# A change to a kernel

A Trainium2 kernel in raw Bass. Each change is traced through the code before it is run; then its result is given, and at the end why.

## The inputs

From the reference program:

~~~python
kernel_name = 'mk_xattn_ffn_d1_seqx_r4_336b1c'
~~~

The reference program's inputs, by name, type and shape:

~~~text
x: float32 [8, 256, 256]
ctx_1024: float32 [8, 256, 256]
L0_xattn_W_q: float32 [256, 256]
L0_xattn_W_k: float32 [256, 256]
L0_xattn_W_v: float32 [256, 256]
L0_xattn_b_v: float32 [256]
L0_xattn_W_o: float32 [256, 256]
L0_xattn_b_o: float32 [256]
L0_ffn_wg: float32 [256, 8]
L0_ffn_w1: float32 [8, 256, 1024]
L0_ffn_b1: float32 [8, 1024]
L0_ffn_w2: float32 [8, 1024, 256]
L0_ffn_b2: float32 [8, 256]
~~~

## The kernel

This version passes the check below. Parts that the changes do not touch are left out, as marked.

~~~python
import struct
from contextlib import ExitStack
import concourse.bass as bass
from concourse import mybir
P = 128
F32 = mybir.dt.float32
F32R = mybir.dt.float32r
BF16 = mybir.dt.bfloat16
I32 = mybir.dt.int32
U32 = mybir.dt.uint32
ALU = mybir.AluOpType
ACT = mybir.ActivationFunctionType
AX_X = mybir.AxisListType.X
HEADS = 16
HD = 16
HPG = 4
# ... lines 17 to 24 left out
EXPERTS = 8
TOPK = 2
BUFS = 3
# ... lines 28 to 35 left out
def attention(nc, sem, sb, persist, x, ctx_in, Wq, Wk, Wv, bv, Wo, bo, wg, w1, b1, w2, b2, xn_rows, out):
    B, S, D = x.shape
    x_all, ident, dl_all, expert_all, ps = (persist[k] for k in ("x_all", "ident", "dl_all", "expert_all", "ps"))
    raw1, raw2, b1_sb, b2_bc = (persist[k] for k in ("raw1", "raw2", "b1_sb", "b2_bc"))
    tri, onesb, in_slot, eq = (persist[k] for k in ("tri", "onesb", "in_slot", "eq"))
    iota_e, iota_s, iota_g, iota_k, iota_p = (persist[k] for k in ("iota_e", "iota_s", "iota_g", "iota_k", "iota_p"))
    started = persist["started"]
    weights_loaded, biases_loaded = persist["weights_loaded"], persist["biases_loaded"]
# ... lines 44 to 46 left out
    bank = [ps[:, 2, :], ps[:, 6, :]]
    first_bank = [ps[:, 3, :], ps[:, 4, :], ps[:, 5, :]]
    w_raw = sb("w_raw", [P, 4, 2, D], F32)
    w_hi = sb("w_hi", [P, 4, 2, D], F32R)
    w_lo = sb("w_lo", [P, 4, 2, D], F32R)
# ... lines 52 to 64 left out
    st2 = sb("st2", [P, 2, 6], F32)
    mv2 = sb("mv2", [P, 2, 2], F32)
    ve2 = sb("ve2", [P, 2, 2], F32)
    rs2 = sb("rs2", [P, 2, 2], F32)
    xT_hi = sb("xT_hi", [P, 2, S], F32R)
    xT_lo = sb("xT_lo", [P, 2, S], F32R)
    cT_hi = sb("cT_hi", [P, 2, S], F32R)
    cT_lo = sb("cT_lo", [P, 2, S], F32R)
    q_part = {c: sb(f"q_{c}", [P, 2, S], BF16) for c in "hml"}
# ... lines 74 to 81 stand in the diff
    nmT = sb("nmT", [2 * HEADS, S], BF16)
    PT = [sb(f"PT{g}", [P, HPG * (S + P)], F32) for g in range(2)]
    OT = sb("OT", [P, GROUPS, S], F32)
    rec = sb("rec", [P, 2, HEADS], F32)
    attn = sb("attn", [P, 2, HEADS, HD], F32)
    aT_hi = sb("aT_hi", [P, 2, S], F32R)
    aT_lo = sb("aT_lo", [P, 2, S], F32R)
    x2n = sb("x2n", [P, 2, D], F32)
    x2T = sb("x2T", [P, 2, S], F32)
    TILES = 2 * B
    EARLY = TILES - 2
    SLOTS = TOPK * TILES
# ... lines 94 to 96 left out
    base = sb("base", [P, EXPERTS, TOPK, EARLY], F32)
# ... lines 98 to 108 left out
    const_tmp, const_ready, ones_ready, v_padded = sem("const_tmp"), sem("const_ready"), sem("ones_ready"), sem("v_padded")
    w_hi_ready, w_lo_ready = sem("w_hi_ready"), sem("w_lo_ready")
    ln1_stats, ln1_pow, xn_ready, xbo_ready = sem("ln1_stats"), sem("ln1_pow"), sem("xn_ready"), sem("xbo_ready")
# ... lines 112 to 119 left out
    q_zeroed = [sem(f"q_zeroed{b}") for b in range(BUFS)]
    k_filled = [sem(f"k_filled{b}") for b in range(BUFS)]
    a_done, max_done, nm_ready, nmT_done, nmT_ready = (sem(n) for n in ("a_done", "max_done", "nm_ready", "nmT_done", "nmT_ready"))
    b_done, exp_done, mask_done, av_done, ot_ready = (sem(n) for n in ("b_done", "exp_done", "mask_done", "av_done", "ot_ready"))
    ott_done, rec_ready, norm_done = sem("ott_done"), sem("rec_ready"), sem("norm_done")
# ... lines 125 to 131 stand in the diff
    in_tile = [free[:, n * TOPK * EARLY * SLOTS:(n + 1) * TOPK * EARLY * SLOTS].rearrange("p (k t g) -> p k t g", k=TOPK, g=SLOTS) for n in range(2)]
    early_count = ps[:, 0, 0:EXPERTS * TOPK * EARLY].rearrange("p (n t) -> p n t", t=EARLY)
    late_count = ps[:, 0, EXPERTS * TOPK * EARLY:EXPERTS * TOPK * TILES].rearrange("p (n t) -> p n t", t=2)
# ... lines 135 to 141 stand in the diff
    def proj_part(s):
        return s + 2 < B
    def max_part(s):
        return -1 <= s < B - 1
    def score_part(s):
        return 0 <= s < B
# ... lines 148 to 164 left out
    with block:
        @block.sync
        def _(sp):
# ... lines 168 to 200 left out
            def step(s):
                to = (s + 2) % BUFS
                if s + 4 < B:
                    sp.wait_ge(cT_lo_ready, s + 3)
                    load_context(s + 4)
                if proj_part(s):
                    if s + 2 >= BUFS:
                        sp.wait_ge(b_done, GROUPS * s)
                    for row in (stack_keys, stack_queries) if s < 0 else (stack_queries, stack_keys):
                        row(s, to)
                if out_part(s):
                    sp.wait_ge(x2n_ready, 2 * s)
                    sp.dma_start(xn_tiles[s - 1], x2n[:, :, :]).then_inc(x2n_stored, 16)
                    sp.dma_start(out_tiles[s - 1], x_all[:, bass.ds(2 * (s - 1), 2), :]).then_inc(x2_stored, 16)
# ... lines 215 to 221 stand in the diff
        def _(pool):
            pool.memset(ident[:, :], 1.0).then_inc(const_tmp, 1)
            pool.wait_ge(const_tmp, 1)
            pool.affine_select(ident[:, :], ident[:, :], [[-1, P]], ALU.is_equal, 0.0, base=0, channel_multiplier=1).then_inc(const_ready, 1)
# ... lines 226 to 229 left out
            def fill_keys(b):
                pool.memset(Ks[b][:, :, :].rearrange("p h t -> p (h t)").bitcast(F32), ONES).then_inc(k_filled[b], 1)
            def zero_queries(b):
                pool.memset(Qs[b][:, :, :].rearrange("p h t -> p (h t)").bitcast(F32), 0.0).then_inc(q_zeroed[b], 1)
# ... lines 234 to 241 left out
            def mask_constants():
                pool.memset(identb[:, :], 1.0).then_inc(const_tmp, 1)
                pool.memset(mask0[:, :, :], 0.0).then_inc(const_tmp, 1)
                pool.memset(mask1[:, :, :], 0.0).then_inc(const_tmp, 1)
                pool.wait_ge(const_tmp, 4)
                pool.affine_select(identb[:, :], identb[:, :], [[-1, P]], ALU.is_equal, 0.0, base=0, channel_multiplier=1).then_inc(const_ready, 1)
                pool.affine_select(mask1[:, :, :], mask1[:, :, :], [[0, 2], [-1, P]], ALU.is_gt, MASKED, base=0, channel_multiplier=1).then_inc(const_ready, 1)
                pool.affine_select(mask0[:, :, :], mask0[:, :, :], [[0, HPG], [-1, P]], ALU.is_gt, MASKED, base=0, channel_multiplier=1).then_inc(const_tmp, 1)
                pool.wait_ge(const_tmp, 5)
                pool.memset(mask0[0:1, :, 0:1], 0.0).then_inc(const_ready, 1)
            def routing_constants():
                exact = dict(allow_small_or_imprecise_dtypes=True)
                pool.memset(tri[:, :], 1.0).then_inc(const_tmp, 1)
                pool.memset(onesb[:, :], 1.0).then_inc(const_tmp, 1)
                pool.memset(carry[:, :, :, :], 1.0).then_inc(const_tmp, 1)
                pool.iota(iota_e[:, :], [[1, EXPERTS]], base=0, channel_multiplier=0, **exact).then_inc(const_tmp, 1)
                pool.iota(iota_s[:, :], [[1, P]], base=0, channel_multiplier=0, **exact).then_inc(const_tmp, 1)
                pool.iota(iota_g[:, :], [[1, iota_g.shape[1]]], base=0, channel_multiplier=0, **exact).then_inc(const_tmp, 1)
                pool.iota(iota_k[:, :], [[0, TOPK], [P, TILES]], base=P, channel_multiplier=0, **exact).then_inc(const_tmp, 1)
                pool.iota(iota_p[:, :], [[1, 1]], base=0, channel_multiplier=1, **exact).then_inc(const_tmp, 1)
                pool.wait_ge(const_tmp, 8)
                pool.affine_select(tri[:, :], tri[:, :], [[1, P]], ALU.is_gt, 0.0, base=0, channel_multiplier=-1).then_inc(const_tmp, 1)
                pool.memset(carry[:, :, :, 0:1], 0.0).then_inc(const_tmp, 1)
            def powers(n, stats, mv, ve, rs, done):
                wait_alone(pool, started, stats, 4 * n + 4)
                pool.tensor_scalar(ve[:, 0, :], mv[:, :, 1], EPS, None, ALU.add).then_inc(done, 1)
                pool.tensor_scalar(ve[:, 1, :], mv[:, :, 0], -1.0, None, ALU.mult).then_inc(done, 1)
                wait_alone(pool, started, done, 4 * n + 2)
# ... lines 270 to 279 stand in the diff
                pool.wait_ge(xn_ready, 2 * (n + 1))
                if first(n, 1):
                    pool.wait_ge(small_loaded, 48)
                xs = x_all[:, bass.ds(2 * n, 2), :]
                pool.tensor_tensor(xs, xs, bo_bc[:, :].unsqueeze(1).broadcast_to([P, 2, D]), ALU.add).then_inc(xbo_ready, 1)
            def mask(s, g):
                wait_alone(pool, started, exp_done, GROUPS * s + g + 1)
                p0 = PT[g % 2][:, 0:HPG * S].rearrange("p (h i) -> p h i", h=HPG)
                p1 = PT[g % 2][:, HPG * S:].rearrange("p (h i) -> p h i", h=HPG)
                pool.affine_select(p0[:, :, 0:1], p0[:, :, 0:1], [[0, HPG], [0, 1]], ALU.is_ge, 0.0, base=0, channel_multiplier=-1)
                pool.affine_select(p0[:, :, 1:P], p0[:, :, 1:P], [[0, HPG], [1, P - 1]], ALU.is_gt, 0.0, base=1, channel_multiplier=-1).then_inc(mask_done, 1)
                pool.affine_select(p1, p1, [[0, HPG], [1, P]], ALU.is_gt, 0.0, base=0, channel_multiplier=-1).then_inc(mask_done, 1)
            def split_context(s):
# ... lines 293 to 295 left out
                pool.tensor_tensor(cT_lo[:, :, :].rearrange("p a b -> p (a b)"), c_sb[s % 2][:, :, :].rearrange("p a b -> p (a b)"),
                                   cT_hi[:, :, :].rearrange("p a b -> p (a b)").bitcast(F32), ALU.subtract).then_inc(cT_lo_ready, 1)
# ... lines 298 to 301 left out
            def step(s):
# ... lines 303 to 305 left out
                    add_bias(s + 2)
                if score_part(s):
                    mask(s, 0)
# ... lines 309 to 317 stand in the diff
                    split_queries(s)
                    split_keys(s)
                if score_part(s):
                    mask(s, 2)
                if s + 3 < B:
# ... lines 323 to 346 left out
        def _(act):
# ... lines 348 to 408 left out
            def normalise_x2(s):
                act.wait_ge(ln2_pow, 4 * s)
                act.wait_ge(x2n_stored, 16 * s)
                normalise(x2n, s - 1, rs2, x2n_ready)
            def copy_x2(s):
                act.wait_ge(x2t_done, s)
                round_bank(x2T, bank[1]).then_inc(x2T_ready, 1)
            def early_rows():
# ... lines 417 to 422 stand in the diff
                    act.wait_ge(max_stacked, 16 * (s + 1))
                act.activation(nmT[:, :], bank[1][0:2 * HEADS, 0:S], ACT.Copy).then_inc(nmT_ready, 1)
                wait_alone(act, started, nmT_ready, s + 2)
                act.dma_start(Qs[(s + 1) % BUFS][ROWS:ROWS + 2, :, :], nmT[:, :]).then_inc(max_stacked, 16)
            def step(s):
                if B - 3 < s < B:
# ... lines 429 to 439 left out
                        exp(s, 3)
                    if out_part(s):
# ... lines 442 to 449 stand in the diff
                        round_context(s)
                    if out_part(s):
                        round_attention(s)
                    if s == B:
# ... lines 454 to 505 left out
        def _(dve):
# ... lines 507 to 514 left out
            def split_weights(n):
                dve.wait_ge(w_hi_ready, WEIGHT_ORDER.index(n) + 1)
                dve.tensor_tensor(weight(n, w_lo), weight(n, w_raw), weight(n, w_hi).bitcast(F32), ALU.subtract).then_inc(w_lo_ready, 1)
# ... lines 518 to 562 left out
            def add_output(s):
                x2 = x_all[:, bass.ds(2 * (s - 1), 2), :]
                dve.wait_ge(op_done, s)
                dve.wait_ge(xbo_ready, s)
                dve.tensor_tensor(x2, bank[1].rearrange("p (t m) -> p t m", t=2), x2, ALU.add).then_inc(x2_ready, 1)
                wait_alone(dve, started, x2_ready, s)
                norm_stats(x2, st2, mv2, ln2_stats, s - 1)
# ... lines 570 to 583 left out
            def split_maxima(s):
# ... lines 585 to 589 left out
                dve.tensor_tensor(nm_s[:, :, 1, :], nm[:, :, :], nm_s[:, :, 0, :], ALU.subtract).then_inc(nm_ready, 1)
            def split_x(s):
                split_lo(xT_lo, xT_hi, bank[0], xT_hi_ready, s + 3, xT_lo_ready)
# ... lines 593 to 597 left out
            def early_onehot():
                dve.wait_ge(top_used, 3 * (B - 1))
                dve.tensor_tensor(onehot[:, :, :, :], expert_all[:, :, 0:EARLY].unsqueeze(1).broadcast_to([P, EXPERTS, TOPK, EARLY]),
                                  iota_e[:, :].unsqueeze(2).unsqueeze(3).broadcast_to([P, EXPERTS, TOPK, EARLY]), ALU.is_equal).then_inc(onehot_ready, 1)
# ... lines 602 to 617 stand in the diff
                                  iota_g[:, :].unsqueeze(1).unsqueeze(1).broadcast_to([P, TOPK, EARLY, SLOTS]), ALU.is_equal).then_inc(eq_ready, 1)
            def early_slots(k, n):
                cols = slice(n * EARLY // 2, (n + 1) * EARLY // 2)
                dve.tensor_tensor(in_slot[:, k, cols, :], spart[:, k, cols].unsqueeze(2).broadcast_to([P, EARLY // 2, P]),
                                  iota_s[:, :].unsqueeze(1).broadcast_to([P, EARLY // 2, P]), ALU.is_equal).then_inc(in_slot_ready, 1)
# ... lines 623 to 632 left out
            def step(s):
# ... lines 634 to 655 left out
                elif s == B:
                    early_onehot()
                    normalise(s, 0)
                    normalise(s, 1)
# ... lines 660 to 667 stand in the diff
                    logits(s)
                elif s == 0:
                    maxima(s, 0)
# ... lines 671 to 676 left out
                    split_weights(3)
                    dve.memset(x2n[:, :, :], 0.0).then_inc(x2n_stored, 16)
# ... lines 679 to 741 left out
        def _(pe):
# ... lines 743 to 760 left out
            def b_scores(s, g):
# ... lines 762 to 770 left out
                for hh in range(HPG):
                    h = HPG * g + hh
                    last = pe.matmul(prob_score[:, HPG * S + hh * P:HPG * S + (hh + 1) * P], Ks[s % BUFS][:, h, P:S], Qs[s % BUFS][:, h, P:S],
                                     start=True, stop=True)
                last.then_inc(b_done, 1)
            def values(s, g):
# ... lines 777 to 783 left out
                for hh in range(HPG):
# ... lines 785 to 787 left out
                    last = pe.matmul(out[:, P:S], V[s % 2][:, 1, h, :], PT[g % 2][:, HPG * S + hh * P:HPG * S + (hh + 1) * P],
                                     start=False, stop=True)
                last.then_inc(av_done, 1)
            def turn_values(s, t):
                if t == 0:
                    pe.wait_ge(ot_ready, 2 * s)
                    if not (s > B - 1):
# ... lines 795 to 799 left out
                for g in range(GROUPS):
                    last = pe.transpose(bank[1 - t][:, g * P:(g + 1) * P], OT[:, g, t * P:(t + 1) * P], ident[:, :])
                last.then_inc(ott_done, 1)
            def turn(to, tile, done):
                for k in range(2):
# ... lines 805 to 810 stand in the diff
                    pe.wait_ge(norm_done, 2 * s)
                elif s == 0:
                    pe.wait_ge(q_rest_ready, 2)
# ... lines 814 to 817 left out
                turn(bank[0], lambda t: xn[:, t, :], tx_done)
            def turn_attention(s):
                pe.wait_ge(norm_done, 2 * s)
                turn(bank[1], lambda t: attn[:, t].rearrange("p h d -> p (h d)"), at_done)
            def turn_x2(s):
                pe.wait_ge(x2n_ready, 2 * s)
                if proj_part(s):
                    pe.wait_ge(q_rest_ready, s + 3)
                turn(bank[1], lambda t: x2n[:, t, :], x2t_done)
            def turn_maxima(s):
# ... lines 828 to 832 left out
                for t in range(2):
                    last = pe.matmul(bank[1][0:2 * HEADS, t * P:(t + 1) * P], nm_s[:, t].rearrange("p a h -> p (a h)"), identb[:, :],
                                     start=True, stop=True)
                last.then_inc(nmT_done, 1)
            def project_turned(to, n, hi, lo, done):
                for f in range(2):
                    m = 0
                    for k in range(2):
                        for w, a in ((w_hi, hi), (w_lo, hi), (w_hi, lo)):
                            m += 1
                            last = pe.matmul(to[:, f * S:(f + 1) * S], w[:, n, k, f * P:(f + 1) * P], a[:, k, :],
                                             start=(m == 1), stop=(m == 6))
                last.then_inc(done, 1)
            def project(to, n, hi, lo, done):
                for t in range(2):
                    m = 0
                    for k in range(2):
                        for a, w in ((hi, w_hi), (lo, w_hi), (hi, w_lo)):
                            m += 1
                            last = pe.matmul(to[:, t * D:(t + 1) * D], a[:, k, t * P:(t + 1) * P], w[:, n, k, :],
# ... lines 853 to 873 left out
                project(values_bank(s), 2, cT_hi, cT_lo, v_done)
            def outputs(s):
                pe.wait_ge(aT_lo_ready, s)
# ... lines 877 to 882 stand in the diff
                    pe.wait_ge(small_loaded, 48)
                if proj_part(s):
                    pe.wait_ge(k_rest_ready, s + 3)
                elif max_part(s):
                    pe.wait_ge(v_ready, s + 2)
                for t in range(2):
                    for k in range(2):
                        last = pe.matmul(bank[0][:, t * EXPERTS:(t + 1) * EXPERTS], x2T[:, k, t * P:(t + 1) * P],
                                         wg_sb[:, k, :], start=(k == 0), stop=(k == 1))
                last.then_inc(rt_done, 1)
            def early_counts():
                pe.wait_ge(onehot_ready, 1)
                pe.wait_ge(max_done, UNITS * B)
# ... lines 896 to 898 left out
                pe.wait_ge(onehot_ready, 2)
                pe.matmul(early_count[:, :, 1:EARLY], onesb[:, :], sums[:, :, 0:EARLY - 1], start=False, stop=True, skip_group_check=True)
                for t in range(2):
# ... lines 902 to 909 stand in the diff
                        last = pe.matmul(ps[:, 1, k * SLOTS:(k + 1) * SLOTS], in_slot[:, k, t, :], in_tile[which][:, k, t, :],
                                         start=(k == 0 and t == 0 and which == 0), stop=True, skip_group_check=True)
                if k == 1 and n == 1:
                    last.then_inc(early_done, 1)
            def step(s):
                if s == B:
# ... lines 916 to 927 stand in the diff
                    a_scores(s, 0)
                    queries(s)
                    b_scores(s, 0)
# ... lines 931 to 1049 left out
            turn_x(0)
            a_scores(-1, 5)
            turn_maxima(-1)
# ... lines 1053 to 1059 stand in the diff
    assert CAP == TOPK * T // E
    ST = CAP // P
    SLOTS = E * ST
    ident, dl_all, expert_all, ps = (persist[k] for k in ("ident", "dl_all", "expert_all", "ps"))
    raw1, raw2, b1_sb, b2_bc = (persist[k] for k in ("raw1", "raw2", "b1_sb", "b2_bc"))
    tri, onesb, in_slot, eq = (persist[k] for k in ("tri", "onesb", "in_slot", "eq"))
    iota_e, iota_s, iota_g, iota_k, iota_p = (persist[k] for k in ("iota_e", "iota_s", "iota_g", "iota_k", "iota_p"))
    weights_loaded, biases_loaded, started = (persist[k] for k in ("weights_loaded", "biases_loaded", "started"))
    onehot = sb("late_onehot", [P, E, TOPK, 2], BF16)
    base = sb("late_base", [P, E, TOPK, 2], F32)
# ... lines 1070 to 1073 left out
    in_tile = [sb(f"late_in_tile{n}", [P, TOPK, 2, SLOTS], BF16) for n in range(2)]
    empty = sb("empty", [P, SLOTS], F32)
    second = sb("second", [P, SLOTS], F32)
    row = sb("row", [P, SLOTS], F32)
    adj = sb("adj", [P, SLOTS], F32)
    ratio = sb("ratio", [P, TILES], F32)
    den = sb("den", [P, TILES], F32)
    gates = sb("gates", [P, TOPK, TILES], F32)
    part = sb("part", [P, 3, KT], BF16)
    rest = sb("rest", [P, 2, KT], F32)
    in_gate = sb("in_gate", [P, KT, 3, SLOTS], BF16)
    slot_gate = sb("slot_gate", [P, SLOTS], F32)
    gather_idx = sb("gather_idx", [P, SLOTS], I32)
# ... lines 1087 to 1096 stand in the diff
    hr = [sb(f"hr{c}", [P, CAP], F32) for c in range(2)]
    h_hi = [sb(f"h_hi{c}", [P, CAP], F32R) for c in range(4)]
    h_lo = [sb(f"h_lo{c}", [P, CAP], F32R) for c in range(4)]
    Yb = sb("Yb", [P, ST, D], F32)
    Y = [sb(f"Y{q}", [P, ST, D], F32) for q in range(2)]
    counted, placed_a, placed_b, table_done = sem("counted"), sem("placed_a"), sem("placed_b"), sem("table_done")
    placed_k, ratio_ready = sem("placed_k"), sem("ratio_ready")
    gate_parts, in_gate_ready, gate_table_done, slot_gate_ready = (sem(n) for n in ("gate_parts", "in_gate_ready", "gate_table_done", "slot_gate_ready"))
    biased = sem("biased")
    gidx_ready, sidx_ready = sem("gidx_ready"), sem("sidx_ready")
# ... lines 1107 to 1113 stand in the diff
    xt_bank = ps[:, 0:2, :]
    h_bank = [ps[:, 2, :], ps[:, 3, :], ps[:, 4, :], ps[:, 7, :]]
    y_bank = [ps[:, 5, :], ps[:, 6, :]]
    last_bank = [ps[:, 5, 0:D], ps[:, 6, 0:D], ps[:, 0, 0:D], ps[:, 1, 0:D]]
    def half_of(small, spare, e, c):
# ... lines 1119 to 1121 left out
    def h_hi_of(e, c):
        return half_of(h_hi, w1_hi[0], e, c)
# ... lines 1124 to 1138 left out
    with block:
# ... lines 1140 to 1157 left out
        def _(pool):
# ... lines 1159 to 1176 left out
            tiles = iota_k[:, :].rearrange("p (k t) -> p k t", k=TOPK)[:, :, EARLY:].unsqueeze(3).broadcast_to([P, TOPK, 2, SLOTS])
# ... lines 1178 to 1185 left out
        def _(act):
            act.activation(ratio[:, :], dl_all[:, :], ACT.Exp).then_inc(ratio_ready, 1)
            def split_weights(e, q, it):
                act.wait_ge(weights_loaded[q], 32 * (it + 1))
                if not (isinstance(e, int) and e < 2):
                    act.wait_ge(f2_part, C * (e - 1))
                for k in range(2):
                    act.activation(w1_hi[q][:, k], raw1[q][:, k], ACT.Copy).then_inc(wh_ready, 1)
                for k in range(2):
                    act.activation(w2_hi[q][:, 4 * k:4 * k + 4], raw2[q][:, 4 * k:4 * k + 4], ACT.Copy).then_inc(wh_ready, 1)
# ... lines 1196 to 1201 left out
            def step(e, q, it):
                act.wait_ge(biases_loaded[q], 32 * (it + 1))
                for c in range(C):
                    act.wait_ge(h_done, C * e + c + 1)
                    if c >= 2:
                        act.wait_ge(hl_ready, C * e + c - 1)
                    elif not (isinstance(e, int) and e < 1):
                        act.wait_ge(hl_ready, C * e + c - 1)
                    act.activation(hr[c % 2][:, :], h_bank[c % 4], ACT.Relu, bias=b1_sb[q][:, c:c + 1]).then_inc(hr_ready, 1)
                    if c == 1 and not static(e, E - 1):
                        split_weights(e + 1, 1 - q, it + q)
                if not static(e, E - 1):
                    turn_rows(e + 1, 1 - q)
# ... lines 1215 to 1221 stand in the diff
        def _(dve):
            chain = [0]
            def then(ins):
# ... lines 1225 to 1227 left out
            queue = expert_all[:, :, EARLY:]
            then(dve.tensor_tensor(onehot[:, :, :, :], queue.unsqueeze(1).broadcast_to([P, E, TOPK, 2]),
                                   iota_e[:, :].unsqueeze(2).unsqueeze(3).broadcast_to([P, E, TOPK, 2]), ALU.is_equal))
# ... lines 1231 to 1235 left out
            then(dve.tensor_scalar(c3[:, :, :], pos[:, :, :], float(P), None, ALU.is_ge))
            for n in range(2, ST):
                then(dve.scalar_tensor_tensor(c3[:, :, :], pos[:, :, :], float(n * P), c3[:, :, :], ALU.is_ge, ALU.add))
            then(dve.scalar_tensor_tensor(grp[:, :, :], queue, float(ST), c3[:, :, :], ALU.mult, ALU.add))
            dve.tensor_tensor(eq[:, :, EARLY:, :], grp[:, :, :].unsqueeze(3).broadcast_to([P, TOPK, 2, SLOTS]),
                              iota_g[:, :].unsqueeze(1).unsqueeze(1).broadcast_to([P, TOPK, 2, SLOTS]), ALU.is_equal).then_inc(placed_b, 1)
            then(dve.scalar_tensor_tensor(spart[:, :, :], c3[:, :, :], -float(P), pos[:, :, :], ALU.mult, ALU.add))
            dve.tensor_tensor(in_slot[:, :, EARLY:, :], spart[:, :, :].unsqueeze(3).broadcast_to([P, TOPK, 2, P]),
                              iota_s[:, :].unsqueeze(1).unsqueeze(1).broadcast_to([P, TOPK, 2, P]), ALU.is_equal).then_inc(placed_b, 1)
            dve.wait_ge(table_done, 1)
# ... lines 1246 to 1253 stand in the diff
                dve.wait_ge(wh_ready, 4 * e + n + 1)
                if n < 2:
                    dve.tensor_tensor(w1_lo[q][:, n], raw1[q][:, n], w1_hi[q][:, n].bitcast(F32), ALU.subtract).then_inc(wl_ready, 1)
                else:
                    k = n - 2
                    dve.tensor_tensor(w2_lo[q][:, 4 * k:4 * k + 4], raw2[q][:, 4 * k:4 * k + 4],
                                      w2_hi[q][:, 4 * k:4 * k + 4].bitcast(F32), ALU.subtract).then_inc(wl_ready, 1)
            def turn_rows(e, q):
                for k in range(2):
                    dve.wait_ge(xt_hi_ready, 2 * e + k + 1)
                    dve.tensor_tensor(XT_lo[q][:, k, :], xt_bank[:, k, :], XT_hi[q][:, k, :].bitcast(F32), ALU.subtract).then_inc(xt_lo_ready, 1)
            def step(e, q, it):
                for c in range(C):
                    dve.wait_ge(hr_ready, C * e + c + 1)
# ... lines 1268 to 1288 left out
                if e == E - 1:
                    for j in range(ST):
                        dve.wait_ge(last_y_done, j + 1)
                        dve.tensor_tensor(Yb[:, j, :], last_bank[j], b2_bc[q][:, :], ALU.add).then_inc(biased, 1)
                        wait_alone(dve, started, biased, 2 * e + j + 1)
                        dve.tensor_scalar(Y[q][:, j, :], Yb[:, j, :], slot_gate[:, ST * e + j:ST * e + j + 1], None, ALU.mult).then_inc(y_ready, 1)
                    return
                dve.wait_ge(f2_part, C * (e + 1))
                for n in range(2):
                    dve.tensor_tensor(Yb[:, 2 * n:2 * n + 2, :], y_bank[n].rearrange("p (j m) -> p j m", j=2),
                                      b2_bc[q][:, :].unsqueeze(1).broadcast_to([P, 2, D]), ALU.add).then_inc(biased, 1)
                for j in range(ST):
# ... lines 1301 to 1308 stand in the diff
            then(dve.tensor_tensor(gates[:, 1, :], gates[:, 0, :], ratio[:, :], ALU.mult))
            left = gates[:, :, :].rearrange("p k t -> p (k t)")
            for n in range(3):
                dve.tensor_copy(part[:, n, :], left).then_inc(gate_parts, 1)
                if n < 2:
                    dve.wait_ge(gate_parts, 2 * n + 1)
                    dve.tensor_tensor(rest[:, n, :], left, part[:, n, :], ALU.subtract).then_inc(gate_parts, 1)
# ... lines 1316 to 1320 left out
        def _(pe):
# ... lines 1322 to 1327 left out
            for k in range(TOPK):
                for t in range(2):
                    for which in range(2):
                        last = pe.matmul(ps[:, 1, k * SLOTS:(k + 1) * SLOTS], in_slot[:, k, EARLY + t, :], in_tile[which][:, k, t, :],
                                         start=False, stop=True, skip_group_check=True)
            last.then_inc(table_done, 1)
            def turn_rows(e, q, it):
                if isinstance(e, int) and e < 1:
                    pe.wait_ge(gidx_ready, 1)
                else:
                    pe.wait_ge(xt_lo_ready, 2 * e)
                for j in range(ST):
                    pe.wait_ge(gathered[q][j], 16 * (it + 1))
                    for k in range(2):
                        last = pe.transpose(xt_bank[:, k, j * P:(j + 1) * P], Xg[q][:, j, k * P:(k + 1) * P], ident[:, :])
                last.then_inc(xt_done, 1)
            def step(e, q, it):
                def layer1(c):
                    if c == 0:
                        pe.wait_ge(wl_ready, 4 * (e + 1))
                    if not (isinstance(e, int) and e < 1 and c < 4):
                        pe.wait_ge(hr_ready, C * e + c - 3)
# ... lines 1350 to 1352 left out
                    for k in range(2):
                        if c == 0:
                            pe.wait_ge(xt_lo_ready, 2 * e + k + 1)
                        for w, a in ((w1_hi, XT_hi), (w1_lo, XT_hi), (w1_hi, XT_lo)):
                            n += 1
                            last = pe.matmul(h_bank[c % 4], w[q][:, k, c, :], a[q][:, k, :], start=(n == 1), stop=(n == 6))
                    last.then_inc(h_done, 1)
                def layer2(c):
# ... lines 1361 to 1363 left out
                    for j in range(ST):
                        for n, (a, w) in enumerate(((h_hi, w2_hi), (h_lo, w2_hi), (h_hi, w2_lo))):
                            last = pe.matmul(y_bank[j // 2][:, (j % 2) * D:(j % 2 + 1) * D], a[c % 4][:, j * P:(j + 1) * P], w[q][:, c, :],
                                             start=(c == 0 and n == 0 and j % 2 == 0), stop=(c == C - 1 and n == 2), skip_group_check=True)
                    last.then_inc(f2_part, 1)
                def last_layer2(j):
                    for c in range(C):
# ... lines 1371 to 1374 left out
                        for n, (a, w) in enumerate(((h_hi_of, w2_hi), (h_lo_of, w2_hi), (h_hi_of, w2_lo))):
                            last = pe.matmul(last_bank[j], a(e, c)[:, j * P:(j + 1) * P], w[q][:, c, :],
# ... lines 1377 to 1387 left out
                for c in range(C):
# ... lines 1389 to 1391 left out
                    if c == C - 4 and isinstance(e, int) and e < 1:
                        pe.wait_ge(in_gate_ready, 3)
                        pe.wait_ge(hr_ready, 5)
                        for n in range(KT):
                            k, t = divmod(n, TILES)
                            last = pe.matmul(h_bank[0][:, k * 3 * SLOTS:(k + 1) * 3 * SLOTS], in_slot[:, k, t, :], in_gate[:, n].rearrange("p a g -> p (a g)"),
                                             start=(n == 0), stop=True, skip_group_check=True)
                        last.then_inc(gate_table_done, 1)
# ... lines 1400 to 1403 left out
def program(nc, x, ctx_1024, Wq, Wk, Wv, bv, Wo, bo, wg, w1, b1, w2, b2, out):
    B, S, D = x.shape
    T = B * S
    C = w1.shape[2]
    KT = TOPK * T // P
    with ExitStack() as ctx:
        def sem(name):
# ... lines 1411 to 1417 stand in the diff
            "dl_all": sb("dl_all", [P, T // P], F32),
            "expert_all": sb("expert_all", [P, TOPK, T // P], F32),
            "tri": sb("tri", [P, P], BF16),
            "onesb": sb("onesb", [P, P], BF16),
            "in_slot": sb("in_slot", [P, TOPK, T // P, P], BF16),
            "eq": sb("eq", [P, TOPK, T // P, TOPK * T // P], BF16),
            "iota_e": sb("iota_e", [P, EXPERTS], F32),
            "iota_s": sb("iota_s", [P, P], BF16),
            "iota_g": sb("iota_g", [P, TOPK * T // P], BF16),
            "iota_k": sb("iota_k", [P, KT], F32),
            "iota_p": sb("iota_p", [P, 1], F32),
            "raw1": [sb(f"raw1_{q}", [P, 2, C, P], F32) for q in range(2)],
            "raw2": [sb(f"raw2_{q}", [P, C, D], F32) for q in range(2)],
# ... lines 1431 to 1436 stand in the diff
        }
        for part, args in ((attention, (x, ctx_1024, Wq, Wk, Wv, bv, Wo, bo, wg, w1, b1, w2, b2, xn_rows, out)),
                           (experts, (out, w1, b1, w2, b2, xn_rows))):
            with ExitStack() as own:
                part(nc, sem, lambda n, s, d: own.enter_context(nc.sbuf_tensor(n, s, d)), persist, *args)
# ... lines 1442 to 1468 left out
~~~

## The check

Each version is built for the chip and then run in the instruction-level simulator with its race detector on. The run must end, and the outputs must be finite and agree with the reference within bounds. A version can fail by a data race, a semaphore race, a deadlock, NaN or inf, wrong values, a read of memory that it has not written, or a refusal by the build. The simulator fills memory that was never written with NaN and refuses most reads of bytes that still belong to an earlier tile.

## Change 1, to the kernel above

~~~diff
--- before.py
+++ after.py
@@ -74,8 +74,14 @@
     k_part = {c: sb(f"k_{c}", [P, 2, S], BF16) for c in "hml"}
     q_rest = sb("q_rest", [P, 2, S], F32)
     k_rest = sb("k_rest", [P, 2, S], F32)
-    Qs = [sb(f"Qs{b}", [P, HEADS, S], BF16) for b in range(BUFS)]
-    Ks = [sb(f"Ks{b}", [P, HEADS, S], BF16) for b in range(BUFS)]
+    w1_hi, w1_lo, w2_hi, w2_lo = (persist[k] for k in ("w1_hi0", "w1_lo0", "w2_hi0", "w2_lo0"))
+    wh_ready, wl_ready = persist["wh_ready"], persist["wl_ready"]
+    def stacked_in(flat):
+        return flat.bitcast(BF16).rearrange("p (h t) -> p h t", h=HEADS)
+    Qs = [stacked_in(w2_hi[:, :, :].rearrange("p c m -> p (c m)")), sb("Qs1", [P, HEADS, S], BF16), sb("Qs2", [P, HEADS, S], BF16)]
+    Ks = [stacked_in(w1_lo[:, :, :, :].rearrange("p k c j -> p (k c j)")), stacked_in(w2_lo[:, :, :].rearrange("p c m -> p (c m)")),
+          stacked_in(w1_hi[:, :, :, :].rearrange("p k c j -> p (k c j)"))]
+    assert (B - 1) % BUFS == 1
     V = [sb(f"V{q}", [P, 2, HEADS, VW], F32) for q in range(2)]
     nm = sb("nm", [P, 2, HEADS], F32)
     nm_s = sb("nm_s", [P, 2, 2, HEADS], BF16)
@@ -125,7 +131,8 @@
     at_done, aT_hi_ready, aT_lo_ready, op_done = sem("at_done"), sem("aT_hi_ready"), sem("aT_lo_ready"), sem("op_done")
     x2_ready, ln2_stats, ln2_pow, x2n_ready, x2n_stored = (sem(n) for n in ("x2_ready", "ln2_stats", "ln2_pow", "x2n_ready", "x2n_stored"))
     x2t_done, x2T_ready, rt_done, lg_ready, top_ready, top_used = (sem(n) for n in ("x2t_done", "x2T_ready", "rt_done", "lg_ready", "top_ready", "top_used"))
-    x2_stored = sem("x2_stored")
+    x2_stored, last_out = sem("x2_stored"), sem("last_out")
+    spare_row = sem("spare_row")
     chained, onehot_ready, counted, eq_ready, in_slot_ready, in_tile_ready, early_done = (
         sem(n) for n in ("early_chained", "early_onehot", "early_counted", "early_eq", "early_in_slot", "early_in_tile", "early_done"))
     free = Qs[(B - 3) % BUFS][:, :, :].rearrange("p h t -> p (h t)")
@@ -135,7 +142,7 @@
     x_tiles = x.rearrange("b (t p) m -> p (b t) m", p=P)
     ctx_tiles = ctx_in.rearrange("b (k p) t -> b p k t", p=P)
     out_tiles = out.rearrange("b (t p) m -> b p t m", p=P)
-    xn_tiles = xn_rows.rearrange("(b t p) m -> b p t m", t=2, p=P)
+    xn_tiles = xn_rows[P:, :].rearrange("(b t p) m -> b p t m", t=2, p=P)
     def steps(step):
         for s in range(B + 1):
             step(s)
@@ -215,7 +222,9 @@
             step(-2)
             step(-1)
             sp.dma_start(x_all[:, 6:, :], x_tiles[:, 6:, :]).then_inc(x_loaded, 16)
+            sp.dma_start(xn_rows[0:1, :], bo.rearrange("(a n) -> a n", a=1)).then_inc(spare_row, 16)
             steps(step)
+            sp.wait_ge(spare_row, 16)
             sp.wait_ge(x2n_stored, 16 * (B + 1))
             sp.wait_ge(x2_stored, 16 * B)
         @block.gpsimd
@@ -270,10 +279,18 @@
                 pool.tensor_tensor(rs[:, 0, :], ve[:, 0, :], half[:, :], ALU.pow).then_inc(done, 1)
                 wait_alone(pool, started, done, 4 * n + 3)
                 pool.tensor_tensor(rs[:, 1, :], ve[:, 1, :], rs[:, 0, :], ALU.mult).then_inc(done, 1)
-            def early_tiles():
+            def early_tiles(k):
                 pool.wait_ge(eq_ready, 1)
-                tiles = iota_k[:, :].rearrange("p (k t) -> p k t", k=TOPK)[:, :, 0:EARLY].unsqueeze(3).broadcast_to([P, TOPK, EARLY, SLOTS])
-                pool.tensor_tensor(in_tile[1], eq[:, :, 0:EARLY, :], tiles, ALU.mult).then_inc(in_tile_ready, 1)
+                tiles = iota_k[:, k * TILES:k * TILES + EARLY].unsqueeze(2).broadcast_to([P, EARLY, SLOTS])
+                pool.tensor_tensor(in_tile[1][:, k], eq[:, k, 0:EARLY, :], tiles, ALU.mult).then_inc(in_tile_ready, 1)
+            def first_weights():
+                for n in range(4):
+                    pool.wait_ge(wh_ready, n + 1)
+                    if n < 2:
+                        pool.tensor_tensor(w1_lo[:, n], raw1[0][:, n], w1_hi[:, n].bitcast(F32), ALU.subtract).then_inc(wl_ready, 1)
+                    else:
+                        half_of = slice(4 * n - 8, 4 * n - 4)
+                        pool.tensor_tensor(w2_lo[:, half_of], raw2[0][:, half_of], w2_hi[:, half_of].bitcast(F32), ALU.subtract).then_inc(wl_ready, 1)
             def norm_powers(n):
                 powers(n, ln1_stats, mv1[n % 2], ve1[n % 2], rs1[n % 2], ln1_pow)
             def add_bias(n):
@@ -309,9 +326,12 @@
                 if B - 3 < s < B:
                     mask(s, 1)
                 if s == B:
-                    early_tiles()
+                    first_weights()
+                    early_tiles(0)
                 if out_part(s):
                     powers(s - 1, ln2_stats, mv2, ve2, rs2, ln2_pow)
+                if s == B:
+                    early_tiles(1)
                 if score_part(s) and not B - 3 < s < B:
                     mask(s, 1)
                 if proj_part(s):
@@ -417,6 +437,13 @@
                 act.wait_ge(eq_ready, 1)
                 for k in range(TOPK):
                     act.activation(in_tile[0][:, k], eq[:, k, 0:EARLY, :], ACT.Copy, scale=iota_p[:, 0:1]).then_inc(in_tile_ready, 1)
+            def first_weights(lo, hi):
+                act.wait_ge(weights_loaded[0], 32)
+                for n in range(lo, hi):
+                    if n < 2:
+                        act.activation(w1_hi[:, n], raw1[0][:, n], ACT.Copy).then_inc(wh_ready, 1)
+                    else:
+                        act.activation(w2_hi[:, 4 * n - 8:4 * n - 4], raw2[0][:, 4 * n - 8:4 * n - 4], ACT.Copy).then_inc(wh_ready, 1)
             def copy_maxima(s):
                 act.wait_ge(nmT_done, s + 2)
                 if not first(s, 0):
@@ -442,8 +469,12 @@
                         copy_x2(s)
                     if max_part(s):
                         copy_maxima(s)
+                    else:
+                        first_weights(0, 3)
                     if score_part(s):
                         values(s, 1)
+                    if s == B - 1:
+                        first_weights(3, 4)
                     prefetch(s - (B - 2) + 2)
                 else:
                     if proj_part(s) and s > 0:
@@ -602,16 +633,25 @@
                 dve.wait_ge(onehot_ready, 1)
                 dve.tensor_tensor_scan(up_to[:, :, :, :].rearrange("p e k t -> p (e k t)"), carry[:, :, :, :].rearrange("p e k t -> p (e k t)"),
                                        onehot[:, :, :, :].rearrange("p e k t -> p (e k t)"), 0.0, ALU.mult, ALU.add).then_inc(onehot_ready, 1)
+            def add_last(t):
+                x2 = x_all[:, 2 * (B - 1) + t, :]
+                dve.wait_ge(last_out, t + 1)
+                dve.wait_ge(xbo_ready, B)
+                dve.tensor_tensor(x2, bank[1 - t][:, 0:D], x2, ALU.add).then_inc(x2_ready, 1)
+                dve.wait_ge(x2_ready, B + t)
+                dve.bn_stats(st2[:, t, :], x2).then_inc(ln2_stats, 1)
+                dve.wait_ge(ln2_stats, 4 * (B - 1) + 2 * t + 1)
+                dve.bn_aggr(mv2[:, t, :], st2[:, t, :]).then_inc(ln2_stats, 1)
             def early_positions():
                 dve.wait_ge(counted, 1)
                 then(dve.tensor_tensor(base[:, :, :, :].rearrange("p e k t -> p (e k t)"), early_count.rearrange("p n t -> p (n t)"),
                                        onehot[:, :, :, :].rearrange("p e k t -> p (e k t)"), ALU.mult))
                 then(dve.tensor_reduce(pos[:, :, :].rearrange("p k t -> p (k t)"), base[:, :, :, :].rearrange("p e k t -> p (k t) e"), AX_X, ALU.add))
                 then(dve.tensor_scalar(pos[:, 1, :], pos[:, 1, :], -1.0, float(CAP - 1), ALU.mult, ALU.add))
+            def early_groups():
                 then(dve.tensor_scalar(c3[:, :, :], pos[:, :, :], float(P), None, ALU.is_ge))
                 for n in range(2, CAP // P):
                     then(dve.scalar_tensor_tensor(c3[:, :, :], pos[:, :, :], float(n * P), c3[:, :, :], ALU.is_ge, ALU.add))
-            def early_groups():
                 then(dve.scalar_tensor_tensor(spart[:, :, :], c3[:, :, :], -float(P), pos[:, :, :], ALU.mult, ALU.add))
                 then(dve.scalar_tensor_tensor(grp[:, :, :], expert_all[:, :, 0:EARLY], float(CAP // P), c3[:, :, :], ALU.mult, ALU.add))
                 dve.tensor_tensor(eq[:, :, 0:EARLY, :], grp[:, :, :].unsqueeze(3).broadcast_to([P, TOPK, EARLY, SLOTS]),
@@ -660,8 +700,10 @@
                     early_positions()
                     split_attention(s)
                     early_groups()
+                    add_last(0)
+                    add_last(1)
+                    dve.wait_ge(ln2_pow, 4 * B)
                     early_slots(0, 0)
-                    add_output(s)
                     early_slots(0, 1)
                     early_slots(1, 0)
                     early_slots(1, 1)
@@ -805,6 +847,12 @@
                     for t in range(2):
                         last = pe.transpose(to[:, k * S + t * P:k * S + (t + 1) * P], tile(t)[:, k * P:(k + 1) * P], ident[:, :])
                 last.then_inc(done, 1)
+            def turn_last(tile, ready, done):
+                for t in range(2):
+                    pe.wait_ge(ready, 2 * B - 1 + t)
+                    for k in range(2):
+                        last = pe.transpose(bank[1][:, k * S + t * P:k * S + (t + 1) * P], tile(t)[:, k * P:(k + 1) * P], ident[:, :])
+                last.then_inc(done, 1)
             def turn_x(s):
                 pe.wait_ge(xn_ready, 2 * (s + 3))
                 if out_part(s):
@@ -877,6 +925,16 @@
                 if s == 1:
                     pe.wait_ge(w_lo_ready, 4)
                 project(bank[1], 3, aT_hi, aT_lo, op_done)
+            def last_outputs():
+                pe.wait_ge(aT_lo_ready, B)
+                pe.wait_ge(norm_done, 2 * B)
+                for t in range(2):
+                    m = 0
+                    for k in range(2):
+                        for a, w in ((aT_hi, w_hi), (aT_lo, w_hi), (aT_hi, w_lo)):
+                            m += 1
+                            last = pe.matmul(bank[1 - t][:, 0:D], a[:, k, t * P:(t + 1) * P], w[:, 3, k, :], start=(m == 1), stop=(m == 6))
+                    last.then_inc(last_out, 1)
             def router(s):
                 pe.wait_ge(x2T_ready, s)
                 if first(s, 2):
@@ -902,8 +960,8 @@
                     last = pe.matmul(late_count[:, :, t], onesb[:, :], sums[:, :, EARLY - 1], start=False, stop=True, skip_group_check=True)
                 last.then_inc(counted, 1)
             def early_table(k, n):
-                if k == 0 and n == 0:
-                    pe.wait_ge(in_tile_ready, 3)
+                if n == 0:
+                    pe.wait_ge(in_tile_ready, 3 + k)
                 pe.wait_ge(in_slot_ready, 2 * k + n + 1)
                 for t in range(n * EARLY // 2, (n + 1) * EARLY // 2):
                     for which in range(2):
@@ -916,12 +974,12 @@
                     turn_values(s, 0)
                     turn_values(s, 1)
                     early_counts()
-                    turn_attention(s)
-                    outputs(s)
+                    turn_last(lambda t: attn[:, t].rearrange("p h d -> p (h d)"), norm_done, at_done)
+                    last_outputs()
+                    turn_last(lambda t: x2n[:, t, :], x2n_ready, x2t_done)
                     early_table(0, 0)
+                    router(s)
                     early_table(0, 1)
-                    turn_x2(s)
-                    router(s)
                     early_table(1, 0)
                     early_table(1, 1)
                 elif s == 0:
@@ -1053,7 +1111,7 @@
             steps(step)
 def experts(nc, sem, sb, persist, out, w1, b1, w2, b2, xn_rows):
     E, D, C, _ = w1.shape
-    T = xn_rows.shape[0]
+    T = xn_rows.shape[0] - P
     TILES = T // P
     KT = TOPK * TILES
     EARLY = TILES - 2
@@ -1087,10 +1145,10 @@
     scatter_idx = sb("scatter_idx", [P, SLOTS], I32)
     gate_sum = sb("gate_sum", [P, TOPK, SLOTS], F32)
     gate_two = sb("gate_two", [P, SLOTS], F32)
-    w1_hi = [sb(f"w1_hi{q}", [P, 2, C, P], F32R) for q in range(2)]
-    w1_lo = [sb(f"w1_lo{q}", [P, 2, C, P], F32R) for q in range(2)]
-    w2_hi = [sb(f"w2_hi{q}", [P, C, D], F32R) for q in range(2)]
-    w2_lo = [sb(f"w2_lo{q}", [P, C, D], F32R) for q in range(2)]
+    w1_hi = [persist["w1_hi0"], sb("w1_hi1", [P, 2, C, P], F32R)]
+    w1_lo = [persist["w1_lo0"], sb("w1_lo1", [P, 2, C, P], F32R)]
+    w2_hi = [persist["w2_hi0"], sb("w2_hi1", [P, C, D], F32R)]
+    w2_lo = [persist["w2_lo0"], sb("w2_lo1", [P, C, D], F32R)]
     Xg = [sb(f"Xg{q}", [P, ST, D], F32) for q in range(2)]
     XT_hi = [sb(f"XT_hi{q}", [P, 2, CAP], F32R) for q in range(2)]
     XT_lo = [sb(f"XT_lo{q}", [P, 2, CAP], F32R) for q in range(2)]
@@ -1107,7 +1165,7 @@
     gathered = [[sem(f"gathered{q}_{j}") for j in range(ST)] for q in range(2)]
     scattered = [sem(f"scattered{q}") for q in range(2)]
     xt_done, xt_hi_ready, xt_lo_ready = sem("xt_done"), sem("xt_hi_ready"), sem("xt_lo_ready")
-    wh_ready, wl_ready = sem("wh_ready"), sem("wl_ready")
+    wh_ready, wl_ready = persist["wh_ready"], persist["wl_ready"]
     h_done, hr_ready, hh_ready, hl_ready = sem("h_done"), sem("hr_ready"), sem("hh_ready"), sem("hl_ready")
     f2_part, last_y_done, y_ready = sem("f2_part"), sem("last_y_done"), sem("y_ready")
     late_count = ps[:, 0, E * TOPK * EARLY:E * TOPK * TILES].rearrange("p (n t) -> p n t", t=2)
@@ -1215,7 +1273,6 @@
             act.wait_ge(placed_b, 1)
             act.activation(in_tile[0][:, :, :, :].rearrange("p k t g -> p k (t g)"), eq[:, :, EARLY:, :].rearrange("p k t g -> p k (t g)"),
                            ACT.Copy, scale=iota_p[:, 0:1]).then_inc(placed_k, 1)
-            split_weights(0, 0, 0)
             turn_rows(0, 0)
             steps(step)(act)
         @block.vector
@@ -1246,8 +1303,8 @@
             first_table, second_table = ps[:, 1, 0:SLOTS], ps[:, 1, SLOTS:2 * SLOTS]
             then(dve.tensor_scalar(empty[:, :], first_table, 0.0, None, ALU.is_equal))
             then(dve.tensor_tensor(second[:, :], empty[:, :], second_table, ALU.mult))
+            dve.tensor_tensor(gather_idx[:, :], second[:, :], first_table, ALU.add).then_inc(gidx_ready, 1)
             then(dve.tensor_tensor(row[:, :], second[:, :], first_table, ALU.add))
-            dve.tensor_scalar(gather_idx[:, :], row[:, :], -float(P), 0.0, ALU.add, ALU.max).then_inc(gidx_ready, 1)
             then(dve.tensor_scalar(adj[:, :], row[:, :], 0.0, 1e6, ALU.is_equal, ALU.mult))
             dve.scalar_tensor_tensor(scatter_idx[:, :], row[:, :], -float(P), adj[:, :], ALU.add, ALU.add).then_inc(sidx_ready, 1)
             def weights_part(e, q, n):
@@ -1301,8 +1358,6 @@
                     if j % 2 == 0:
                         wait_alone(dve, started, biased, 2 * e + j // 2 + 1)
                     dve.tensor_scalar(Y[q][:, j, :], Yb[:, j, :], slot_gate[:, bass.ds(ST * e + j, 1)], None, ALU.mult).then_inc(y_ready, 1)
-            for n in range(4):
-                weights_part(0, 0, n)
             dve.wait_ge(ratio_ready, 1)
             then(dve.tensor_scalar(den[:, :], ratio[:, :], 1.0, None, ALU.add))
             then(dve.reciprocal(gates[:, 0, :], den[:, :]))
@@ -1411,7 +1466,7 @@
             return ctx.enter_context(nc.semaphore(name))
         def sb(name, shape, dt):
             return ctx.enter_context(nc.sbuf_tensor(name, shape, dt))
-        xn_rows = nc.dram_tensor("xn_rows", [T, D], F32, kind="Internal").ap()
+        xn_rows = nc.dram_tensor("xn_rows", [P + T, D], F32, kind="Internal").ap()
         persist = {
             "x_all": sb("x_all", [P, T // P, D], F32),
             "ident": sb("ident", [P, P], F32),
@@ -1431,6 +1486,12 @@
             "b1_sb": [sb(f"b1_sb{q}", [P, C], F32) for q in range(2)],
             "b2_bc": [sb(f"b2_bc{q}", [P, D], F32) for q in range(2)],
             "ps": ctx.enter_context(nc.psum_tensor("ps", [P, 8, 512], F32)),
+            "w1_hi0": sb("w1_hi0", [P, 2, C, P], F32R),
+            "w1_lo0": sb("w1_lo0", [P, 2, C, P], F32R),
+            "w2_hi0": sb("w2_hi0", [P, C, D], F32R),
+            "w2_lo0": sb("w2_lo0", [P, C, D], F32R),
+            "wh_ready": sem("wh_ready"),
+            "wl_ready": sem("wl_ready"),
             "weights_loaded": [sem(f"weights_loaded{q}") for q in range(2)],
             "biases_loaded": [sem(f"biases_loaded{q}") for q in range(2)],
             "started": sem("started"),
~~~

### Trace

1. Hunks in order.
- Qs[0] becomes a BF16 view of w2_hi0, and Ks[0], Ks[1], Ks[2] become views of w1_lo0, w2_lo0, w1_hi0. Qs1 and Qs2 stay separate.
- New semaphores `last_out` and `spare_row`. `xn_tiles` skips P rows.
- SP stores `bo` into row 0 of xn_rows.
- Pool: `early_tiles(k)` and `first_weights()`, with new order at s == B.
- ACT: `first_weights(0, 3)` and `(3, 4)` at s = B-1.
- DVE: `add_last(t)`, the c3 work moved into `early_groups`, and a wait on `ln2_pow`.
- PE: `turn_last`, `last_outputs` (banks 6 and 2), and a new order of `early_table`.
- Experts: T loses P, set 0 of the split weights comes from persist, and splitting for e = 0 is removed on ACT and DVE. `gather_idx` is computed before `row`.
- Program: xn_rows grows to P+T, and persist gains four buffers and two semaphores.

2. Sizes. S = 256 and D = 256. CAP = 64·B must split into 128s, x_all runs past tile 6, and `(B - 1) % BUFS == 1`; B = 8 fits. Then TILES = 16, EARLY = 14, SLOTS = 32, ST = 4 and C = 8. Each weight buffer is 2048 × 4 = 8192 bytes, and a stack is 16·256·2 = 8192 bytes. The views match. SBUF moves 32 KiB from one owner to another, with no growth. `free` is Qs[5 % 3] = Qs2, so in_tile does not touch the weights.

3. Does ACT overwrite a live stack? `first_weights(0, 3)` runs where `max_part(s)` is false in the branch `B - 3 < s < B`, so at s = 7. It writes w1_hi (Ks[2], last used by scores of s = 5) and half of w2_hi (Qs[0], last used at s = 6). `exp(s, 3)` for s = 7 stands earlier on ACT. Its input is the scores of step 7, and matmuls complete in program order. The old reads are finished.

4. Does Pool overwrite Ks[1]? w2_lo is written after `pool.wait_ge(wh_ready, 3)`, raised by ACT after exp(7, 3), hence after the last b_scores. w1_lo is Ks[0] of s = 6, older still. F32R output from a Pool subtract of F32 inputs is the form already used for cT_lo. wh_ready reaches 4 and wl_ready reaches 4, which is what `4 * (e + 1)` at e = 0 needs. Whether the raw loads are issued before ACT waits `weights_loaded[0]` for 32 depends on `prefetch`, whose body is left out.

5. PSUM in the last step. `turn_last` on attn writes bank 6 tile 0 after norm_done 15, when normalise(8, 0) has read it. `last_outputs` waits aT_lo_ready 8, so bank 6 has been read by the split, and norm_done 16, so bank 2 has been read. `add_last(0)` reads bank 6 and `add_last(1)` reads bank 2. The x2n turn waits x2n_ready 15, which follows ln2_pow 32, which follows ln2_stats 32, which follows both reads. The router then takes bank 2 safely.

6. Counts in add_last. x2_ready stands at 7, and the waits 8 and 9 fit. ln2_stats stands at 28; bn_stats gives 29 (wait 29), aggr 30, bn_stats 31 (wait 31), aggr 32. Pool waits 4·7+4 = 32. mv2 reuse is ordered through PE's turn of the previous x2n and then last_out.

7. Can `in_tile_ready, 3 + k` be met by different increments? ACT gives two and Pool gives two. Pool's first comes before its powers, which PE has already depended on through x2n_ready. Even with ACT 0 plus Pool 0 and 1, both k = 0 tables exist. The place of early_rows relative to normalise_x2 on ACT is left out; with early_rows first, the three counted increments are fixed. k = 1 waits for all four.

8. Cyclic wait? DVE finishes early_groups before add_last; Pool's early_tiles(0) itself waits only for eq_ready, and stands behind first_weights, which waits for ACT's wh_ready; Pool's powers need add_last, which needs PE's last_outputs, which needs split_attention. DVE waits ln2_pow before early_slots, and PE asks for in_slot only after the x2n turn. No cycle appears.

9. Rows. iota_k has base P, so a table entry is P + token. Without subtracting P it indexes the shifted xn_rows. An empty slot gives 0, the row filled from `bo` and waited on by `sp.wait_ge(spare_row, 16)`. Rows 1 to 127 are never named. A bound on the gather, if any, is in left-out lines.

10. The index hunk. Before, the order was `then(row)`, reading first_table, and only then gather_idx from `row` with `gidx_ready`. Now:
`dve.tensor_tensor(gather_idx[:, :], second[:, :], first_table, ALU.add).then_inc(gidx_ready, 1)`
`then(dve.tensor_tensor(row[:, :], second[:, :], first_table, ALU.add))`
first_table is `ps[:, 1, 0:SLOTS]`, bank 1, columns 0 to 31. So bank 1 is read once more after the signal. Who writes bank 1 next?

11. PE's turn_rows for e = 0 waits `pe.wait_ge(gidx_ready, 1)`, then `gathered[q][j]` for 16, then transposes into `xt_bank[:, k, j * P:(j + 1) * P]` with `xt_bank = ps[:, 0:2, :]`. At j = 0, k = 1 it writes bank 1, columns 0 to 127, over the bytes that `row` reads. Does `gathered` close it? The gather needs gather_idx, which gidx_ready covers, not `row`. `then` chains DVE to itself, and sidx_ready, which does follow `row`, is not in this wait list. The gather's latency makes an overlap unlikely in time, but that is no ordering. The Trainium skill's PSUM page calls for guarding a bank by semaphore and names a TensorE write against a VectorE read of one bank as a collision.

12. The other removed waits: DVE's weights_part(0) and ACT's split_weights(0) carried only weight waits, and persist counts replace them. `step(0)` on PE waits wl_ready 4, already reached in the attention block.

13. Weighing. The attention tail and aliasing look ordered, apart from the points that steps 4 and 7 leave to left-out lines. The open fault is the late read of first_table in bank 1 against PE's transpose released by gidx_ready and the gather. It would be met by a detector that follows ordering, on every schedule. A left-out wait that makes the gather follow `row` would clear it. The forecast is a data race at that read.

Verdict before the run: it fails with a data race (chance of passing: 36 in 100).

### Result

The version failed with a data race.

~~~text
PsumBankConflict: PSUM bank conflict (core 0): PE WRITE(ps) and the earlier DVE READ(ps) both use PSUM bank 1, partitions 0-31, and nothing orders them: the earlier instruction is DVE instruction #361 and engine PE is only synchronized with DVE instructions through #360.
Prior Instruction I-4457 : DVE TensorTensor out=[dt.float32@row_set:[[32, 128], [1, 32]]] in=[dt.float32@second_set:[[32, 128], [1, 32]], dt.float32@ps_set+512:[[4096, 128], [1, 32]]] op=AluOpType.add  update:S[placed_a]++1
Current Instruction I-5007 :  PE Matmult out=[dt.float32@ps_set+512:[[4096, 128], [1, 128]]] in=[dt.float32@ident_set:[[128, 128], [1, 128]], dt.float32@Xg0_set+128:[[1024, 128], [1, 128]]] start_tensor_calc=True stop_tensor_calc=True is_transpose=True tile_size=(128, 128) tile_position=(0, 0) 
~~~

## Trying a fix

Steps 10 and 11 found it: DVE #361 is `row`'s read of bank 1, #360 is `gather_idx`, and I-5007 is the e = 0 transpose at j = 0, k = 1. PE must wait past #361. `sidx_ready` follows it and leaves the gather's early release alone.

~~~diff
--- before.py
+++ after.py
@@ -1389,5 +1389,5 @@
             def turn_rows(e, q, it):
                 if isinstance(e, int) and e < 1:
-                    pe.wait_ge(gidx_ready, 1)
+                    pe.wait_ge(sidx_ready, 1)
                 else:
                     pe.wait_ge(xt_lo_ready, 2 * e)
~~~

`scatter_idx` comes after `row` through the `then` chain and raises `sidx_ready` once, so PE's transposes follow every printed DVE read of `first_table` and `second_table`. Those DVE instructions need nothing from the waiting transposes, so no cycle is added, and no count or buffer changes. The risk is a later fault that the first one hid: reuse of the shared weight set, the gather's left-out bound, or a wrong value. Chance of passing: 83 in 100.

The patched version passed the check.

The passing run confirms that ordering PE after `sidx_ready` closes the conflict; the patched version was not run on a chip. The patch cures the fault and keeps the early gather. The first transposes now also wait for `adj` and `scatter_idx`, which the bank conflict does not require. Placing the `row` add before the `gather_idx` add would also do, at the cost of the gather's earlier release. No later fault appeared.

## Why change 1 failed

The PSUM page of the Trainium skill gives the rule: a TensorE write and a VectorE read of one bank and quadrant need an ordering. Before the change, `gather_idx` was computed from `row`, so `gidx_ready` also covered the last read of the bank.

On a chip an overlap would raise `PSUM_COLLISION`, but the gather DMA, with about 2 µs of fixed cost, lies between. Harm is therefore unclear.

The trace in hindsight. The forecast of a data race was right, and steps 10 and 11 decided it.

The message also agrees with the sizes inferred in step 2: `Xg0` has a pitch of 1024 = 4 · 256, so ST = 4, and the reads span 32 columns.

The trace left three points to left-out lines: the raw loads before `weights_loaded[0]` (step 4), the place of `early_rows` (step 7) and the gather's bounds (step 9). The patched version differs from the failing one in one wait, and its passing run reported no fault at any of them, though it does not show where `early_rows` is placed. The unseen wait that step 13 allowed for did not order the read.

To carry over. When a change signals a consumer earlier by moving a producer ahead of another instruction, check whether the moved-past instruction still reads memory that is written on the strength of that signal with no other wait to order the two; in PSUM this covers any part of the same bank and quadrant. A DMA that depends only on the signalled result does not order that read.
